# A change to a kernel

A Trainium2 kernel in Tile for eight cores. Each change is traced through the code before it is run; then its result is given, and at the end why.

## The inputs

From the reference program:

~~~python
kernel_name = 'mk_seq_postln_d1_jaxref_r8_39c0b5'
~~~

The reference program's inputs, by name, type and shape, before any split over the cores:

~~~text
L0_attn_x: bfloat16 [1, 2048, 128]
L0_attn_W_dq: bfloat16 [64, 128]
L0_attn_W_uq: bfloat16 [128, 64]
L0_attn_W_dkv: bfloat16 [64, 128]
L0_attn_W_uk: bfloat16 [128, 64]
L0_attn_W_uv: bfloat16 [128, 64]
L0_attn_W_o: bfloat16 [128, 128]
L0_ffn_w_router: bfloat16 [128, 8]
L0_ffn_wi: bfloat16 [8, 128, 512]
L0_ffn_wo: bfloat16 [8, 512, 128]
~~~

## The kernel

This version passes the check below.

~~~python
from concourse import mybir
import concourse.bass as bass
F32 = mybir.dt.float32
BF = mybir.dt.bfloat16
F16 = mybir.dt.float16
I32 = mybir.dt.int32
U32 = mybir.dt.uint32
ALU = mybir.AluOpType
AF = mybir.ActivationFunctionType
AX = mybir.AxisListType
ET = mybir.EngineType
RG = [list(range(8))]
SCALE = 8.0 ** -0.5
EPS = 1e-5
CAP = 80.0
HEAD = 155.0
TOP = 212.0
SAFE = 1e-30
def input_shard_spec():
    return {"L0_attn_W_o": (("core_a", "core_b", "hbm"), None)}
def exchange(tc, o, i, **k):
    with tc.collective(replica_groups=RG, shared_outs=[o], sems=1) as cc:
        (r,) = cc.sems
        inc = cc.remote_dma_broadcast_einops(o, i, remote_sem=r, **k)
        cc.wait_inc(r, inc, acquire=[o])
def kernel(tc, ins, outs):
    nc = tc.nc
    with tc.sbuf_pool(name="const", bufs=1) as cp, tc.sbuf_pool(name="work", bufs=1) as wp, \
            tc.psum_pool(name="ps", bufs=1) as ps:
        with tc.manual_schedule(engines={ET.PE, ET.Activation, ET.DVE}):
            body(tc, nc, ins, outs[0], cp, wp, ps)
def body(tc, nc, ins, out, cp, wp, ps):
    x = ins["L0_attn_x"]
    V_, A_, T_, G_ = nc.vector, nc.scalar, nc.tensor, nc.gpsimd
    def sb(shape, dt, name):
        return cp.tile(shape, dt, name=name)
    def tmp(shape, dt, name, bufs=2):
        return wp.tile(shape, dt, name=name, tag=name, bufs=bufs)
    cnt = [2]
    def bank(i):
        return ps.tile([128, 512], F32, name=f"bank{i}", tag=f"bank{i}", bufs=1, offset=2048 * i)
    def pair():
        i = cnt[0] % 3
        cnt[0] += 1
        return i
    def stile():
        i = pair()
        return ps.tile([128, 2, 512], F32, name=f"pair{i}", tag=f"pair{i}", bufs=1, offset=4096 * i)
    def stwo():
        i = pair()
        return bank(2 * i), bank(2 * i + 1)
    def mtile():
        return bank(7)
    iop = sb([128, 1], I32, "iop")
    ioc = sb([128, 128], F32, "ioc")
    wuq = sb([128, 64], BF, "wuq")
    wuk = sb([128, 64], BF, "wuk")
    wuv = sb([128, 64], BF, "wuv")
    wdq = sb([64, 128], BF, "wdq")
    wdkv = sb([64, 128], BF, "wdkv")
    wo_s = sb([16, 128], BF, "wo_s")
    xt = sb([128, 2, 8, 128], BF, "xt")
    warm = sb([128, 128], BF, "warm")
    A_.preload_act_table_set("natural_log_exp_and_others")
    nc.sync.dma_start(out=wuq[:], in_=ins["L0_attn_W_uq"][:, :])
    nc.sync.dma_start(out=wuk[:], in_=ins["L0_attn_W_uk"][:, :])
    nc.sync.dma_start(out=wdq[:], in_=ins["L0_attn_W_dq"][:, :])
    nc.sync.dma_start(out=wdkv[:], in_=ins["L0_attn_W_dkv"][:, :])
    for hf in range(2):
        nc.sync.dma_start(out=xt[:, hf], in_=x[0, 1024 * hf:1024 * hf + 1024, :].rearrange("(p j) c -> p j c", j=8))
    V_.memset(warm[:], 0.5)
    G_.iota(iop[:], [[0, 1]], base=0, channel_multiplier=1)
    G_.iota(ioc[:], [[1, 128]], base=0, channel_multiplier=0, allow_small_or_imprecise_dtypes=True)
    G_.dma_start(out=wo_s[:], in_=ins["L0_attn_W_o"][:, :])
    G_.dma_start(out=wuv[:], in_=ins["L0_attn_W_uv"][:, :])
    pid_v = V_.partition_id()
    pid_g = G_.partition_id()
    pid_s = nc.sync.partition_id()
    iopf = sb([128, 1], F32, "iopf")
    V_.tensor_copy(iopf[:], iop[:])
    idf = sb([128, 128], F32, "idf")
    V_.tensor_scalar(idf[:], ioc[:], iopf[:, 0:1], None, ALU.is_equal)
    idb = sb([128, 128], BF, "idb")
    V_.tensor_copy(idb[:], idf[:])
    PH = sb([128, 4, 32], F16, "PH")
    PL = sb([128, 4, 32], F16, "PL")
    G_.memset(PH[:], 0.0)
    G_.memset(PL[:], 0.0)
    wdqs = sb([64, 16], F32, "wdqs")
    G_.tensor_copy(wdqs[:], wdq[:, bass.ds(pid_g * 16, 16)])
    wdkv32 = sb([64, 128], F32, "wdkv32")
    G_.tensor_copy(wdkv32[:], wdkv[:])
    CP = sb([128, 4, 4, 128], F16, "CP")
    G_.memset(CP[:, 1], 0.0)
    V = sb([128, 16, 2, 9], F32, "V")
    G_.memset(V[:, :, :, 8:9], 1.0)
    qmi = sb([128, 1], I32, "qmi")
    V_.tensor_single_scalar(qmi[:], iop[:], 31, ALU.bitwise_and)
    qm = sb([128, 1], F32, "qm")
    V_.tensor_copy(qm[:], qmi[:])
    row0 = sb([128, 1], F32, "row0")
    t0 = sb([128, 1], F32, "t0")
    t1 = sb([128, 1], F32, "t1")
    mnk = sb([128, 1], F32, "mnk")
    mnq = sb([128, 1], F32, "mnq")
    idh = sb([128, 128], F16, "idh")
    hkm = sb([128, 2, 128], F16, "hkm")
    hm = sb([128, 2], F32, "hm")
    hbi = sb([128, 1], I32, "hbi")
    hb = sb([128, 1], F32, "hb")
    WSC = bank(6)
    def keep_warm(n, cols=512, dst=None):
        for _ in range(n):
            T_.matmul((WSC if dst is None else dst)[:, 0:cols], warm[:],
                      warm[:].unsqueeze(1).to_broadcast([128, cols // 128, 128]), start=True, stop=True)
    keep_warm(5)
    keep_warm(1, 128)
    m = mtile()
    T_.matmul(m[0:64, 0:128], wuq[:], idb[:], start=True, stop=True)
    T_.matmul(m[0:64, 128:192], wuq[:], wuk[:], start=True, stop=True)
    keep_warm(2)
    U = sb([64, 64], F32, "U")
    V_.tensor_copy(U[:], m[0:64, 128:192])
    uqs = sb([64, 16], BF, "uqs")
    V_.tensor_copy(uqs[:], m[0:64, bass.ds(pid_v * 16, 16)])
    V_.tensor_single_scalar(row0[:], qm[:], 0.0, ALU.is_equal)
    V_.tensor_single_scalar(t0[:], qm[:], 9.0, ALU.is_ge)
    V_.tensor_single_scalar(t1[:], qm[:], 17.0, ALU.is_ge)
    V_.tensor_single_scalar(hbi[:], iop[:], 5, ALU.logical_shift_right)
    V_.tensor_single_scalar(mnq[:], t1[:], -1.0, ALU.mult)
    V_.tensor_sub(mnk[:], t1[:], t0[:])
    V_.tensor_copy(hb[:], hbi[:])
    w = mtile()
    T_.matmul(w[0:64, 64:80], U[:], wdqs[:], start=True, stop=True)
    T_.matmul(w[:, 0:16], wdq[:], uqs[:], start=True, stop=True)
    keep_warm(1)
    kv = sb([64, 16], F32, "kv")
    V_.tensor_copy(kv[:], w[0:64, 64:80])
    V_.tensor_add(mnk[:], mnk[:], row0[:])
    for h in range(2):
        V_.tensor_single_scalar(hm[:, h:h + 1], hb[:], float(h), ALU.is_equal)
    V_.tensor_copy(idh[:], idf[:])
    T_.matmul(w[:, 16:32], wdkv32[:], kv[:], start=True, stop=True)
    w4 = w[:, 0:32].rearrange("p (g d) -> p g d", g=4).unsqueeze(2).to_broadcast([128, 4, 3, 8])
    PH4 = PH[:, :, 1:25].rearrange("p g (a d) -> p g a d", a=3)
    PL4 = PL[:, :, 1:25].rearrange("p g (a d) -> p g a d", a=3)
    V_.tensor_copy(PH4, w4)
    V_.tensor_tensor(PL4, w4, PH4, ALU.subtract)
    xT = sb([128, 2048], BF, "xT")
    def transpose_x(g, dst):
        hf, lo = g // 2, 64 * (g % 2)
        sv = dst.rearrange("c (p j) -> c j p", j=8)
        for j in range(8):
            T_.matmul(sv[:, j, :], xt[lo:lo + 64, hf, j, :], idb[lo:lo + 64, lo:lo + 64], start=True, stop=True)
    QA = sb([128, 2048], F16, "QA")
    KA = sb([128, 2048], F16, "KA")
    WT = {0: PH, 1: PL}
    def project(dst, qk, G):
        cols = slice(512 * G, 512 * G + 512)
        for n in range(2):
            for par in range(2):
                T_.matmul(dst[64 * par:64 * par + 64, :],
                          WT[n][:, 2 * qk:2 * qk + 2, :].rearrange("p h c -> p (h c)"), xT[:, cols],
                          start=n == 0, stop=n == 1)
    kxs = []
    def norm_a(blocks, nv):
        for n_, blk in enumerate(blocks):
            T_.matmul(nv[:, 32 * n_:32 * n_ + 32], xT[:, 128 * blk:128 * blk + 128], PH[:, :, 1:9],
                      start=True, stop=True)
    def norm_b(sq, nb):
        n2 = sb([128, 4, nb], F32, f"n2{len(kxs)}")
        V_.reduce_sum(n2[:].rearrange("p g b -> p b g"), sq[:].rearrange("p (b g d) -> p b g d", b=nb, g=4), axis=AX.X)
        return n2
    def norm_c(n2, nb, nv):
        T_.matmul(nv[0:2 * nb, 384:512], n2[:, 2:4, :].rearrange("p h b -> p (h b)"), idf[:], start=True, stop=True)
        km = tmp([24, 1], F32, "km")
        V_.reduce_max(km[0:2 * nb], nv[0:2 * nb, 384:512], axis=AX.X)
        return km
    def norm_d(km, nb, nv):
        T_.matmul(nv[:, 0:2 * nb], km[0:2 * nb, 0:1].to_broadcast([2 * nb, 128]), idf[0:2 * nb, 0:2 * nb],
                  start=True, stop=True)
        kx = sb([128, 2], F32, f"kx{len(kxs)}")
        V_.reduce_max(kx[:], nv[:, 0:2 * nb].rearrange("p (h b) -> p h b", h=2), axis=AX.X)
        if kxs:
            V_.tensor_tensor(kx[:], kx[:], kxs[-1][:], ALU.max)
        kxs.append(kx)
    def norm_e(n2, nb):
        b9 = tmp([128, 12, 2], F32, "b9")
        V_.scalar_tensor_tensor(b9[:, 0:nb], n2[:, 0:2, :].rearrange("p h b -> p b h"), 9.05,
                                kxs[-1][:].unsqueeze(1).to_broadcast([128, nb, 2]), ALU.mult, ALU.mult)
        bi = tmp([128, 12, 2], I32, "bi")
        V_.tensor_single_scalar(bi[:, 0:nb], b9[:, 0:nb].bitcast(I32), 1, ALU.logical_shift_right)
        bs = sb([128, nb, 2], I32, f"bs{len(kxs)}")
        V_.tensor_single_scalar(bs[:], bi[:, 0:nb], 0x1FC00000, ALU.add)
        return bs
    def sample(G, hq, dst):
        for i in range(1 if G == 0 else 0, 4):
            T_.matmul(dst[:, 128 * i:128 * i + 128], hq[:, 128 * i:128 * i + 128], hkm[:, :, 0:64],
                      start=True, stop=True)
    def sample0(hq, dst):
        T_.matmul(dst[:, 0:256], hq[:, 0:128], hkm[:].rearrange("p h k -> p (h k)"), start=True, stop=True)
        for h in range(2):
            T_.matmul(dst[:, 128 * h:128 * h + 128], idb[:], negm[:], start=False, stop=True, skip_group_check=True)
    def ref_max(cm, dst, i0):
        V_.reduce_max(cm[:, i0:4].rearrange("p i h -> p (i h)"),
                      dst[:, 128 * i0:512].rearrange("p (i h k) -> p (i h) k", i=4 - i0, h=2), axis=AX.X)
    def ref_place(G, cm, bs, b0):
        i0 = 1 if G == 0 else 0
        cr = tmp([128, 4, 2], F32, "cr")
        V_.scalar_tensor_tensor(cr[:, i0:4], bs[:].bitcast(F32)[:, b0 + i0:b0 + 4, :], -3 * (TOP + HEAD), cm[:, i0:4],
                                ALU.add, ALU.max)
        if i0:
            V_.tensor_copy(cr[:, 0, :], cm[:, 0, :])
        V_.tensor_scalar(CP[:, G].rearrange("p i (a h z) -> p i a h z", a=2, h=2)[:, :, :, :, 0],
                         cr[:].unsqueeze(2).to_broadcast([128, 4, 2, 2]), -1.0 / 3, -HEAD, ALU.mult, ALU.add)
    def place_ref(G, dst):
        for i in range(4):
            T_.matmul(dst[:, 128 * i:128 * i + 128], CP[:, G, i, :], idh[:], start=False, stop=True,
                      skip_group_check=True)
    def low(dst, hi, mn, src):
        V_.scalar_tensor_tensor(dst, hi, mn[:, 0:1], src, ALU.mult, ALU.add)
    def hik(dst, src, act):
        if act:
            A_.activation(dst, src, AF.Identity, bias=row0[:, 0:1])
        else:
            V_.tensor_scalar(dst, src, row0[:, 0:1], None, ALU.add)
    def hiq(dst, src, act):
        if act:
            A_.activation(dst, src, AF.Copy)
        else:
            V_.tensor_copy(dst, src)
    def qc(G):
        return slice(512 * G, 512 * G + 512)
    WVh = sb([128, 16], F16, "WVh")
    WVl = sb([128, 16], F16, "WVl")
    woT = sb([128, 16], BF, "woT")
    kvv = sb([64, 16], F32, "kvv")
    def value_weights_a(m):
        T_.matmul(m[:, 0:16], wo_s[:], idb[0:16, 0:16], start=True, stop=True)
        A_.activation(woT[:], m[:, 0:16], AF.Copy)
    def value_weights_b(m):
        T_.matmul(m[0:64, 16:32], wuv[:], woT[:], start=True, stop=True)
        A_.activation(kvv[:], m[0:64, 16:32], AF.Copy)
    def value_weights_c(m):
        T_.matmul(m[:, 32:48], wdkv32[:], kvv[:], start=True, stop=True)
        A_.activation(WVh[:], m[:, 32:48], AF.Copy)
        V_.tensor_tensor(WVl[:], m[:, 32:48], WVh[:], ALU.subtract)
    negm = sb([128, 128], BF, "negm")
    negT = sb([128, 128], BF, "negT")
    hk0 = sb([128, 512], F16, "hk0")
    hk1 = sb([128, 512], F16, "hk1")
    hq0 = sb([128, 512], F16, "hq0")
    hq1 = sb([128, 512], F16, "hq1")
    bk0, bq1, bx0, bx1, bx2, bx3 = bank(0), bank(1), bank(2), bank(3), bank(4), bank(5)
    nv = WSC
    transpose_x(0, bx0[:])
    A_.activation(xT[:, 0:512], bx0[:], AF.Copy)
    transpose_x(1, bx1[:])
    V_.tensor_copy(xT[:, 512:1024], bx1[:])
    bw = mtile()
    value_weights_a(bw)
    project(bk0[:], 1, 0)
    for h in range(2):
        A_.activation(hkm[:, h, :], bk0[:, 0:128], AF.Copy, scale=hm[:, h:h + 1])
    value_weights_b(bw)
    project(bq1[:], 0, 1)
    hiq(hq1[:], bq1[:], False)
    norm_a(range(8), nv)
    sq = sb([128, 256], F32, "sq8a")
    A_.activation(sq[:], nv[:, 0:256], AF.Square)
    n2 = norm_b(sq, 8)
    value_weights_c(bw)
    hik(hk0[:], bk0[:], True)
    ms = bank(3)
    sample(1, hq1, ms[:])
    km = norm_c(n2, 8, nv)
    cm1 = tmp([128, 4, 2], F32, "cm")
    ref_max(cm1, ms, 0)
    bk1 = bank(2)
    project(bk1[:], 1, 1)
    norm_d(km, 8, nv)
    bs = norm_e(n2, 8)
    ref_place(1, cm1, bs, 4)
    bq0 = WSC
    project(bq0[:], 0, 0)
    hiq(hq0[:], bq0[:], True)
    transpose_x(2, bx2[:])
    transpose_x(3, bx3[:])
    A_.activation(xT[:, 1024:1536], bx2[:], AF.Copy)
    A_.activation(xT[:, 1536:2048], bx3[:], AF.Copy)
    low(KA[:, qc(0)], hk0[:], mnk, bk0[:])
    hik(hk1[:], bk1[:], True)
    place_ref(1, bq1[:])
    low(QA[:, qc(1)], hq1[:], mnq, bq1[:])
    sel = sb([128, 18], F32, "sel")
    mT = sb([128, 128], F32, "mT")
    W15 = sb([128, 15, 128], BF, "W15")
    Wp = sb([128, 8, 128], BF, "Wp")
    onesb = sb([128, 128], BF, "onesb")
    epst = sb([128, 1], F32, "epst")
    wr = sb([128, 8], BF, "wr")
    wr32 = sb([128, 8], F32, "wr32")
    wrc = sb([128, 8], F32, "wrc")
    cen = sb([128, 128], F32, "cen")
    xo = sb([128, 2, 128], BF, "xo")
    wi = sb([128, 8, 512], BF, "wi")
    wo = sb([128, 8, 4, 128], BF, "wo")
    nc.sync.dma_start(out=xo[:], in_=x[0, :, :].rearrange("(T p r) c -> p T r c", T=2, r=8)[:, :, bass.ds(pid_s, 1), :])
    nc.sync.dma_start(out=wr[:], in_=ins["L0_ffn_w_router"][:, :])
    for hh in range(2):
        nc.sync.dma_start(out=wi[:, 4 * hh:4 * hh + 4, :],
                          in_=ins["L0_ffn_wi"][4 * hh:4 * hh + 4].rearrange("e h f -> h e f"))
        nc.sync.dma_start(out=wo[:, 4 * hh:4 * hh + 4, :, :],
                          in_=ins["L0_ffn_wo"][4 * hh:4 * hh + 4].rearrange("e (p f) h -> p e f h", f=4))
    G_.memset(CP[:, 0], 0.0)
    G_.tensor_scalar(negm[:], ioc[:], iopf[:, 0:1], -1e30, ALU.is_gt, ALU.mult)
    G_.tensor_scalar(negT[:], ioc[:], iopf[:, 0:1], -1e30, ALU.is_lt, ALU.mult)
    G_.tensor_scalar(mT[:], ioc[:], iopf[:, 0:1], None, ALU.is_ge)
    G_.memset(CP[:, 2:4], 0.0)
    G_.memset(epst[:], EPS)
    strict = sb([128, 128], BF, "strict")
    G_.tensor_scalar(strict[:], ioc[:], iopf[:, 0:1], None, ALU.is_gt)
    G_.tensor_copy(W15[:, 0:8, :], strict[:].unsqueeze(1).to_broadcast([128, 8, 128]))
    incl = sb([128, 128], BF, "incl")
    G_.tensor_copy(incl[:], mT[:])
    G_.tensor_copy(W15[:, 8:15, :], incl[:].unsqueeze(1).to_broadcast([128, 7, 128]))
    G_.tensor_copy(Wp[:].rearrange("p s q -> p (s q)"),
                   W15[:].rearrange("p s q -> p (s q)")[:, bass.ds(pid_g * 128, 1024)])
    G_.memset(onesb[:], 1.0)
    G_.tensor_copy(wr32[:], wr[:])
    G_.tensor_single_scalar(cen[:], idf[:], 1.0 / 128, ALU.subtract)
    tgt = sb([128, 1], F32, "tgt")
    def consts():
        V_.tensor_scalar(hbi[:], iop[:], 5, 1, ALU.logical_shift_right, ALU.bitwise_and)
        V_.tensor_copy(hb[:], hbi[:])
        V_.scalar_tensor_tensor(tgt[:], hb[:], 9.0, qm[:], ALU.mult, ALU.add)
        V_.scalar_tensor_tensor(tgt[:], t0[:], -100.0, tgt[:], ALU.mult, ALU.add)
        V_.tensor_scalar(sel[:], ioc[:, 0:18], tgt[:, 0:1], None, ALU.is_equal)
    def router_const():
        m = mtile()
        T_.matmul(m[:, 0:8], cen[:], wr32[:], start=True, stop=True)
        V_.tensor_copy(wrc[:], m[:, 0:8])
    def values(b0, nb, m=None):
        m = mtile() if m is None else m
        for n_ in range(nb):
            blk = b0 + n_
            for n, W_ in enumerate((WVh, WVl)):
                T_.matmul(m[:, 16 * n_:16 * n_ + 16], xT[:, 128 * blk:128 * blk + 128], W_[:], start=n == 0, stop=n == 1)
        V_.tensor_copy(V[:, b0:b0 + nb, :, 0:8], m[:, 0:16 * nb].rearrange("p (b h d) -> p b h d", b=nb, h=2))
    st = {}
    def late_q(G):
        m = mtile()
        project(m[:], 0, G)
        q32 = tmp([128, 512], F32, "q32")
        V_.tensor_copy(q32[:], m[:])
        hq_ = tmp([128, 512], F16, "hql")
        G_.tensor_copy(hq_[:], q32[:])
        G_.tensor_tensor(QA[:, qc(G)], hq_[:], mnq[:, 0:1].to_broadcast([128, 512]), ALU.mult)
        qp = sb([128, 512], F16, f"qp{G}")
        G_.tensor_tensor(qp[:], QA[:, qc(G)], q32[:], ALU.add)
        st["hq%d" % G], st["qp%d" % G] = hq_, qp
    def late_place(G):
        m = mtile()
        for i in range(4):
            T_.matmul(m[:, 128 * i:128 * i + 128], CP[:, G, i, :], idh[:], start=True, stop=True)
        V_.tensor_tensor(QA[:, qc(G)], m[:], st["qp%d" % G][:], ALU.add)
    def late_k(G):
        m = mtile()
        hk_ = tmp([128, 512], F16, "hkl", 1)
        project(m[:], 1, G)
        hik(hk_[:], m[:], False)
        low(KA[:, qc(G)], hk_[:], mnk, m[:])
    def late_sample(G, b0):
        cm = tmp([128, 4, 2], F32, "cm")
        m = mtile()
        sample(G, st["hq%d" % G], m[:])
        ref_max(cm, m, 0)
        ref_place(G, cm, st["bs8"], b0)
    def group0_a():
        cm = tmp([128, 4, 2], F32, "cm")
        m, m0 = mtile(), bank(3)
        sample(0, hq0, m[:])
        sample0(hq0, m0)
        ref_max(cm, m, 1)
        V_.reduce_max(cm[:, 0, :], m0[:, 0:256].rearrange("p (h k) -> p h k", h=2), axis=AX.X)
        ref_place(0, cm, bs, 0)
        low(KA[:, qc(1)], hk1[:], mnk, bk1[:])
    def group0_b():
        place_ref(0, bq0[:])
        low(QA[:, qc(0)], hq0[:], mnq, bq0[:])
    def norm8_a():
        m = mtile()
        norm_a(range(8, 16), m[:])
        nqk = tmp([128, 256], F32, "nqk")
        V_.tensor_copy(nqk[:], m[:, 0:256])
        sq = sb([128, 256], F32, "sq8b")
        G_.tensor_tensor(sq[:], nqk[:], nqk[:], ALU.mult)
        st["sq8"] = sq
    def norm8_c():
        st["n8"] = norm_b(st["sq8"], 8)
        st["km"] = norm_c(st["n8"], 8, mtile())
    def norm8_d():
        norm_d(st["km"], 8, mtile())
        st["bs8"] = norm_e(st["n8"], 8)
    st["yt"] = WSC
    def units(G):
        full = [[[(j, 0, 512, 0)], [(j + 1, 0, 512, 0)]] for j in range(0, 4 * G, 2)]
        return full + [[[(4 * G, 0, 512, 0)], [(4 * G + 1, 128, 384, 0)]],
                       [[(4 * G + 2, 256, 256, 0), (4 * G + 3, 384, 128, 256)]]]
    def scores(G, unit, exact=False):
        ts = [stile() for _ in unit]
        for t, tile_ in zip(ts, unit):
            for (j, off, wdt, col) in tile_:
                for h in range(2):
                    r = 32 * (2 * (j % 2) * (len(tile_) == 1) + h)
                    T_.matmul(t[:, h, col:col + wdt], KA[r:r + 32, 128 * j:128 * j + 128],
                              QA[r:r + 32, 512 * G + off:512 * G + off + wdt], start=True, stop=True)
                if (j == 0 and G == 0) or (exact and j >= 4 * G):
                    for h in range(2):
                        T_.matmul(t[:, h, col:col + 128], idb[:], negT[:], start=False, stop=True, skip_group_check=True)
        Ps = []
        for t, tile_ in zip(ts, unit):
            wtot = sum(c[2] for c in tile_)
            P = tmp([128, 2, 512], F32, "P", 9)
            A_.activation(P[:, :, 0:wtot], t[:, :, 0:wtot], AF.Exp, scale=SCALE)
            Ps.append(P)
        return Ps
    def mask(G, unit, Ps, last):
        for P, tile_ in zip(Ps, unit):
            for (j, off, wdt, col) in tile_:
                if j >= 4 * G and j > 0:
                    (V_ if last else G_).tensor_tensor(P[:, :, col:col + 128], P[:, :, col:col + 128],
                                                       mT[:].unsqueeze(1).to_broadcast([128, 2, 128]), ALU.mult)
    def pv(G, unit, Ps):
        yt = st["yt"]
        for P, tile_ in zip(Ps, unit):
            for (j, off, wdt, col) in tile_:
                for h in range(2):
                    r = 32 * (2 * (j % 2) + h)
                    T_.matmul(yt[r:r + 9, off:off + wdt], V[:, j, h, :], P[:, h, col:col + wdt],
                              start=j < 2, stop=j >= 4 * G + 2)
    Y = sb([128, 2, 8, 16], F32, "Y")
    def finish_a(G, last):
        ysb = tmp([128, 512], F32, "ysb")
        yt = st["yt"]
        if last:
            A_.activation(ysb[:], yt[:], AF.Copy)
        else:
            V_.tensor_copy(ysb[:], yt[:])
        if G == 1:
            V_.memset(yt[64:128, 0:128], 0.0)
        st["ysb"] = ysb
    okc = sb([128, 2], F32, "okc")
    def finish_b(G, exact=False):
        b = G % 2
        ysb = st["ysb"]
        m = mtile()
        mv = m[:, 0:144].rearrange("p (s c) -> p s c", s=8)
        yv = ysb[:].rearrange("p (t s) -> p s t", s=8)
        for a in range(2):
            for S in range(8):
                p0 = 64 * b + 32 * a
                T_.matmul(mv[p0:p0 + 32, S, :], yv[:, S, 32 * a:32 * a + 32], sel[:], start=True, stop=True)
        rng = slice(64 * b, 64 * b + 64)
        mvh = mv[rng].rearrange("p s (h c) -> p s h c", h=2)
        rec = tmp([128, 8, 2], F32, "rec")
        V_.reciprocal(rec[rng], mvh[:, :, :, 8])
        yn = tmp([128, 8, 16], F32, "yn")
        V_.tensor_tensor(yn[rng].rearrange("p s (h d) -> p s h d", h=2), mvh[:, :, :, 0:8],
                         rec[rng].unsqueeze(3).to_broadcast([64, 8, 2, 8]), ALU.mult)
        exchange(tc, Y[rng, G // 2], yn[rng], rearrange="R p S c -> S p R c")
        if not exact:
            ok = tmp([128, 8, 2], F32, "ok")
            V_.tensor_single_scalar(ok[rng], mvh[:, :, :, 8], SAFE, ALU.is_ge)
            V_.tensor_reduce(okc[rng, G // 2:G // 2 + 1], ok[rng].rearrange("p s h -> p (s h)"), axis=AX.X, op=ALU.min)
    def ln_stats(z, name):
        s6 = tmp([128, 6], F32, name + "s")
        V_.bn_stats(s6[:], z)
        mv = tmp([128, 2], F32, name + "m")
        V_.bn_aggr(mv[:], s6[:])
        lnv = tmp([128, 1], F32, name + "l")
        A_.activation(lnv[:], mv[:, 1:2], AF.Ln, bias=epst[:, 0:1])
        r = tmp([128, 1], F32, name + "r")
        A_.activation(r[:], lnv[:], AF.Exp, scale=-0.5)
        return mv, r
    def ln_apply(dst, z, mv, r):
        V_.tensor_scalar(dst, z, mv[:, 0:1], r[:, 0:1], ALU.subtract, ALU.mult)
    x1 = sb([128, 2, 128], F32, "x1")
    OUT = sb([128, 2, 128], BF, "OUT")
    ALLO = sb([128, 2, 8, 128], BF, "ALLO")
    mo = [dict(), dict()]
    def moe_z(T):
        z = tmp([128, 128], F32, "z")
        V_.tensor_add(z[:], Y[:, T].rearrange("p r c -> p (r c)"), xo[:, T, :])
        m = bank((7, 0)[T])
        T_.matmul(m[:, 0:128], z[:], idf[:], start=True, stop=True)
        mo[T].update(z=z, zm=m)
    def moe_zT(T):
        zT = tmp([128, 128], F32, "zT")
        V_.tensor_copy(zT[:], mo[T]["zm"][:, 0:128])
        m = bank((7, 1)[T])
        T_.matmul(m[:, 0:8], zT[:], wrc[:], start=True, stop=True)
        mo[T]["lgs"] = m
    def moe_route(T):
        lg = mo[T]["lgs"]
        mx = tmp([128, 8], F32, "mx")
        ix = tmp([128, 8], U32, "ix")
        V_.max_with_indices(mx[:], ix[:], lg[:, 0:8])
        ixf = tmp([128, 2], F32, "ixf")
        V_.tensor_copy(ixf[:], ix[:, 0:2])
        mk17 = tmp([128, 17], BF, "mk")
        mk = mk17[:, 0:16].rearrange("p (k e) -> p k e", k=2)
        V_.tensor_tensor(mk, ioc[:, 0:8].unsqueeze(1).to_broadcast([128, 2, 8]),
                         ixf[:].unsqueeze(2).to_broadcast([128, 2, 8]), ALU.is_equal)
        V_.tensor_tensor(mk17[:, 16:17], okc[:, 0:1], okc[:, T:T + 1], ALU.mult)
        MA = tmp([128, 8, 17], BF, "MA")
        exchange(tc, MA[:], mk17[:], repeat="R p c -> S p R c")
        mo[T]["lnm"], mo[T]["lnr"] = ln_stats(mo[T]["z"][:], "ln1")
        ln_apply(x1[:, T, :], mo[T]["z"][:], mo[T]["lnm"], mo[T]["lnr"])
        m = bank((7, 2)[T])
        T_.matmul(m[:, 0:128], x1[:, T, :], idf[:], start=True, stop=True)
        xTb = tmp([128, 128], BF, "xTb")
        if T == 1:
            A_.activation(xTb[:], m[:, 0:128], AF.Copy)
        else:
            V_.tensor_copy(xTb[:], m[:, 0:128])
        mo[T].update(MA=MA, mk=mk, mx=mx, xTb=xTb)
    def moe_gates(T):
        mx, mk, r = mo[T]["mx"], mo[T]["mk"], mo[T]["lnr"]
        nmx = tmp([128, 1], F32, "nmx")
        V_.tensor_scalar(nmx[:], mx[:, 0:1], r[:, 0:1], -1.0, ALU.mult, ALU.mult)
        ex = tmp([128, 8], F32, "ex")
        sm = tmp([128, 1], F32, "sm")
        A_.activation(ex[:], mx[:], AF.Exp, bias=nmx[:, 0:1], scale=r[:, 0:1], accum_out=sm[:])
        rs = tmp([128, 1], F32, "rs")
        V_.reciprocal(rs[:], sm[:])
        gt = tmp([128, 2], F32, "gt")
        V_.tensor_scalar(gt[:], ex[:, 0:2], rs[:, 0:1], None, ALU.mult)
        gm = tmp([128, 2, 8], F32, "gm")
        V_.tensor_tensor(gm[:], mk, gt[:].unsqueeze(2).to_broadcast([128, 2, 8]), ALU.mult)
        mo[T]["gm"] = gm
    bad = sb([1, 1], I32, "bad")
    def moe_pos(T):
        MA, gm = mo[T]["MA"], mo[T]["gm"]
        pos = mtile()
        for k in range(8):
            T_.matmul(pos[:, 0:16], Wp[:, k, :], MA[:, 7 - k, 0:16], start=k == 0, stop=False)
        for k in range(8):
            T_.matmul(pos[:, 8:16], onesb[:], MA[:, k, 0:8], start=False, stop=k == 7)
        if T == 1:
            for k in range(8):
                T_.matmul(pos[0:1, 16:17], onesb[:, 0:1], MA[:, k, 16:17], start=k == 0, stop=k == 7)
        cb2 = tmp([128, 16], F32, "cb2")
        V_.scalar_tensor_tensor(cb2[:], pos[:, 0:16], CAP, gm[:].rearrange("p k e -> p (k e)"), ALU.is_lt, ALU.mult)
        cb = tmp([128, 8], F32, "cb")
        V_.tensor_add(cb[:], cb2[:, 0:8], cb2[:, 8:16])
        mo[T]["cb"] = cb
        if T == 1:
            V_.tensor_scalar(bad[:], pos[0:1, 16:17], -1.0, 1024.0, ALU.mult, ALU.add)
    def ffn_in(T, e, hp, act):
        for f in range(4):
            T_.matmul(hp[:, 128 * f:128 * f + 128], wi[:, e, f::4], mo[T]["xTb"][:], start=True, stop=True)
        hT = tmp([128, 512], BF, "hT%d" % T, 6)
        if act:
            A_.activation(hT[:], hp, AF.Relu)
        else:
            V_.tensor_relu(hT[:], hp)
        mo[T]["h%d" % e] = hT
    def ffn_out(T, e, o):
        hT = mo[T]["h%d" % e]
        for f in range(4):
            T_.matmul(o, hT[:, 128 * f:128 * f + 128], wo[:, e, f, :], start=f == 0, stop=f == 3)
    def combine(T, e, o):
        if e == 0:
            mo[T]["acc"] = tmp([128, 128], F32, "acc")
        acc = mo[T]["acc"]
        V_.scalar_tensor_tensor(acc[:], o, mo[T]["cb"][:, e:e + 1], x1[:, T, :] if e == 0 else acc[:], ALU.mult, ALU.add)
    def moe_end(T):
        acc = mo[T]["acc"]
        mv, r = ln_stats(acc[:], "ln2")
        ln_apply(OUT[:, T, :], acc[:], mv, r)
        exchange(tc, ALLO[:, T], OUT[:, T, :], repeat="R p c -> S p R c")
        nc.sync.dma_start(out=out[0, 1024 * T:1024 * T + 1024, :].rearrange("(p r) c -> p (r c)", r=8),
                          in_=ALLO[:, T].rearrange("p r c -> p (r c)"))
    def ffn0_in(e):
        m = mtile()
        ffn_in(0, e, m[:], False)
    def ffn0_out(*es):
        m = mtile()
        for n_, e in enumerate(es):
            ffn_out(0, e, m[:, 128 * n_:128 * n_ + 128])
        for n_, e in enumerate(es):
            combine(0, e, m[:, 128 * n_:128 * n_ + 128])
    def ffn_all(T, between):
        Oa, Ob = bank(4), bank(5)
        hp = [bank(i)[:] for i in range(4)]
        def o1(e):
            return (Oa if e < 4 else Ob)[:, 128 * (e % 4):128 * (e % 4) + 128]
        for e in range(4):
            ffn_in(T, e, hp[e], e % 2 == 0)
        ffn_out(T, 0, o1(0))
        ffn_out(T, 1, o1(1))
        ffn_in(T, 4, hp[0], True)
        ffn_in(T, 5, hp[1], False)
        between()
        ffn_out(T, 2, o1(2))
        ffn_out(T, 3, o1(3))
        ffn_in(T, 6, hp[2], True)
        ffn_in(T, 7, hp[3], False)
        for e in range(4, 8):
            ffn_out(T, e, o1(e))
        cb = mo[T]["cb"]
        tt = tmp([128, 5, 128], F32, "tt", 1)
        t0_ = tmp([128, 128], F32, "t0_")
        for e in range(4):
            A_.activation(t0_[:] if e == 0 else tt[:, e - 1, :], o1(e), AF.Copy, scale=cb[:, e:e + 1])
        V_.scalar_tensor_tensor(tt[:, 3, :], o1(4), cb[:, 4:5], x1[:, T, :], ALU.mult, ALU.add)
        V_.scalar_tensor_tensor(tt[:, 4, :], o1(5), cb[:, 5:6], t0_[:], ALU.mult, ALU.add)
        V_.scalar_tensor_tensor(tt[:, 3, :], o1(6), cb[:, 6:7], tt[:, 3, :], ALU.mult, ALU.add)
        V_.scalar_tensor_tensor(tt[:, 4, :], o1(7), cb[:, 7:8], tt[:, 4, :], ALU.mult, ALU.add)
        acc = tmp([128, 128], F32, "acc")
        V_.reduce_sum(acc[:], tt[:].rearrange("p e c -> p c e"), axis=AX.X)
        mo[T]["acc"] = acc
    def L(f, *a):
        return lambda: f(*a)
    steps = [(G, u) for G in (1, 0, 2, 3) for u in units(G)]
    def warm0(n):
        return lambda: keep_warm(n, dst=WSC)
    fills = {
        0: ([group0_a], [L(values, 0, 8)]),
        1: ([group0_b], [L(late_q, 2)]),
        2: ([], [norm8_a]),
        3: ([], [norm8_c]),
        4: ([norm8_d], [consts]),
        5: ([L(late_sample, 2, 0)], [L(late_place, 2)]),
        6: ([L(finish_b, 1)], [L(late_k, 2)]),
        7: ([L(values, 8, 8)], [L(late_q, 3)]),
        8: ([L(finish_b, 0)], [L(late_sample, 3, 4)]),
        9: ([router_const], [L(late_place, 3)]),
        10: ([L(late_k, 3)], [L(moe_z, 0)]),
        11: ([L(moe_zT, 0)], [L(moe_route, 0)]),
        12: ([L(moe_gates, 0)], [L(ffn0_in, 0)]),
        13: ([L(ffn0_in, 1)], [L(moe_pos, 0)]),
        14: ([L(finish_b, 2)], [L(ffn0_out, 0, 1)]),
        15: ([L(ffn0_in, 2)], [L(ffn0_in, 3)]),
        16: ([L(ffn0_out, 2, 3)], [L(ffn0_in, 4)]),
        17: ([L(ffn0_in, 5)], [L(ffn0_out, 4, 5)]),
        18: ([L(ffn0_in, 6)], [L(ffn0_in, 7)]),
        19: ([L(ffn0_out, 6, 7)], []),
        20: ([], []),
    }
    N = len(steps)
    Pq = {}
    nxt = 0
    for k in range(N + 2):
        if k < N:
            Pq[k] = scores(*steps[k])
        if 0 < k <= N:
            p = k - 1
            mask(*steps[p], Pq[p], p >= N - 2)
        for f in fills.get(k, ([], []))[0]:
            f()
        while nxt < N and nxt + 2 <= k:
            G, u = steps[nxt]
            pv(G, u, Pq.pop(nxt))
            nxt += 1
            if nxt == N or steps[nxt][0] != G:
                finish_a(G, nxt == N)
        for f in fills.get(k, ([], []))[1]:
            f()
    finish_b(3)
    moe_end(0)
    moe_z(1)
    moe_zT(1)
    moe_route(1)
    moe_gates(1)
    ffn_all(1, L(moe_pos, 1))
    moe_end(1)
    flag = nc.values_load(bad[0:1, 0:1], min_val=0, max_val=1024)
    with tc.If(flag > 0):
        cm = sb([128, 4, 2, 5], F32, "cmx")
        for G in range(4):
            V_.memset(cm[:], -1e30)
            for i in range(4):
                q0 = 512 * G + 128 * i
                for n_, k0 in enumerate(range(0, q0 + 128, 512)):
                    wd = min(512, q0 + 128 - k0)
                    for h in range(2):
                        t = bank(h)
                        T_.matmul(t[:, 0:wd], QA[32 * h:32 * h + 32, q0:q0 + 128], KA[32 * h:32 * h + 32, k0:k0 + wd],
                                  start=True, stop=True)
                        if k0 + wd == q0 + 128:
                            T_.matmul(t[:, wd - 128:wd], idb[:], negm[:], start=False, stop=True,
                                      skip_group_check=True)
                        V_.reduce_max(cm[:, i, h, n_:n_ + 1], t[:, 0:wd], axis=AX.X)
            cr = tmp([128, 4, 2], F32, "cr")
            V_.reduce_max(cr[:], cm[:], axis=AX.X)
            V_.tensor_scalar(CP[:, G].rearrange("p i (a h z) -> p i a h z", a=2, h=2)[:, :, :, :, 0],
                             cr[:].unsqueeze(2).to_broadcast([128, 4, 2, 2]), -1.0, None, ALU.mult)
            m = mtile()
            for i in range(4):
                T_.matmul(m[:, 128 * i:128 * i + 128], CP[:, G, i, :], idh[:], start=True, stop=True)
            V_.tensor_tensor(QA[:, qc(G)], m[:], QA[:, qc(G)], ALU.add)
        for G in (1, 0, 2, 3):
            for unit in units(G):
                pv(G, unit, scores(G, unit, True))
            finish_a(G, False)
            finish_b(G, True)
        for T in range(2):
            moe_z(T)
            moe_zT(T)
            moe_route(T)
            moe_gates(T)
            ffn_all(T, L(moe_pos, T))
            moe_end(T)
~~~

## The check

Each version is built for the chip and then run in the instruction-level simulator with its race detector on. The run must end, and the outputs must be finite and agree with the reference within bounds. A version can fail by a data race, a semaphore race, a deadlock, NaN or inf, wrong values, a read of memory that it has not written, or a refusal by the build. The simulator fills memory that was never written with NaN and refuses most reads of bytes that still belong to an earlier tile. Tile gives a tile its slot at its first write; tiles of one tag take their slots in the order in which the code first writes them, while other ready work may be reordered; a deadlock over slots is found when the kernel is built. The race detector takes semaphore waits and drains, with what follows from them, as order. Queue order serves between TensorE's matmuls and transposes, except in the row-tile case below; on another engine it does not order a compute instruction's write after an earlier compute instruction's read, whatever the distance. It also counts as data races, when nothing orders them, two engines on one PSUM bank and 32-partition quadrant, reads included; two matmuls from different row tiles of one tiling mode into one bank and quadrant; and two Pool instructions in which different Q7 cores both read or both write the same 16 partitions, the cores being counted from each operand's start partition. A wait on an engine's compute instruction covers its earlier compute instructions. Most reads of SBUF or PSUM bytes last written under another tensor's name are refused, padding included.

## Change 1, to the kernel above

~~~diff
--- before.py
+++ after.py
@@ -394,7 +394,7 @@
         nqk = tmp([128, 256], F32, "nqk")
         V_.tensor_copy(nqk[:], m[:, 0:256])
         sq = sb([128, 256], F32, "sq8b")
-        G_.tensor_tensor(sq[:], nqk[:], nqk[:], ALU.mult)
+        V_.tensor_tensor(sq[:], nqk[:], nqk[:], ALU.mult)
         st["sq8"] = sq
     def norm8_c():
         st["n8"] = norm_b(st["sq8"], 8)
@@ -425,12 +425,12 @@
             A_.activation(P[:, :, 0:wtot], t[:, :, 0:wtot], AF.Exp, scale=SCALE)
             Ps.append(P)
         return Ps
-    def mask(G, unit, Ps, last):
+    def mask(G, unit, Ps):
         for P, tile_ in zip(Ps, unit):
             for (j, off, wdt, col) in tile_:
                 if j >= 4 * G and j > 0:
-                    (V_ if last else G_).tensor_tensor(P[:, :, col:col + 128], P[:, :, col:col + 128],
-                                                       mT[:].unsqueeze(1).to_broadcast([128, 2, 128]), ALU.mult)
+                    G_.tensor_tensor(P[:, :, col:col + 128], P[:, :, col:col + 128],
+                                     mT[:].unsqueeze(1).to_broadcast([128, 2, 128]), ALU.mult)
     def pv(G, unit, Ps):
         yt = st["yt"]
         for P, tile_ in zip(Ps, unit):
@@ -517,6 +517,8 @@
         exchange(tc, MA[:], mk17[:], repeat="R p c -> S p R c")
         mo[T]["lnm"], mo[T]["lnr"] = ln_stats(mo[T]["z"][:], "ln1")
         ln_apply(x1[:, T, :], mo[T]["z"][:], mo[T]["lnm"], mo[T]["lnr"])
+        mo[T].update(MA=MA, mk=mk, mx=mx)
+    def moe_x1T(T):
         m = bank((7, 2)[T])
         T_.matmul(m[:, 0:128], x1[:, T, :], idf[:], start=True, stop=True)
         xTb = tmp([128, 128], BF, "xTb")
@@ -524,7 +526,7 @@
             A_.activation(xTb[:], m[:, 0:128], AF.Copy)
         else:
             V_.tensor_copy(xTb[:], m[:, 0:128])
-        mo[T].update(MA=MA, mk=mk, mx=mx, xTb=xTb)
+        mo[T]["xTb"] = xTb
     def moe_gates(T):
         mx, mk, r = mo[T]["mx"], mo[T]["mk"], mo[T]["lnr"]
         nmx = tmp([128, 1], F32, "nmx")
@@ -630,34 +632,34 @@
         0: ([group0_a], [L(values, 0, 8)]),
         1: ([group0_b], [L(late_q, 2)]),
         2: ([], [norm8_a]),
-        3: ([], [norm8_c]),
-        4: ([norm8_d], [consts]),
-        5: ([L(late_sample, 2, 0)], [L(late_place, 2)]),
+        3: ([consts], [norm8_c]),
+        4: ([norm8_d], [L(late_sample, 2, 0)]),
+        5: ([L(late_place, 2)], []),
         6: ([L(finish_b, 1)], [L(late_k, 2)]),
-        7: ([L(values, 8, 8)], [L(late_q, 3)]),
-        8: ([L(finish_b, 0)], [L(late_sample, 3, 4)]),
-        9: ([router_const], [L(late_place, 3)]),
-        10: ([L(late_k, 3)], [L(moe_z, 0)]),
-        11: ([L(moe_zT, 0)], [L(moe_route, 0)]),
-        12: ([L(moe_gates, 0)], [L(ffn0_in, 0)]),
-        13: ([L(ffn0_in, 1)], [L(moe_pos, 0)]),
-        14: ([L(finish_b, 2)], [L(ffn0_out, 0, 1)]),
-        15: ([L(ffn0_in, 2)], [L(ffn0_in, 3)]),
-        16: ([L(ffn0_out, 2, 3)], [L(ffn0_in, 4)]),
-        17: ([L(ffn0_in, 5)], [L(ffn0_out, 4, 5)]),
-        18: ([L(ffn0_in, 6)], [L(ffn0_in, 7)]),
-        19: ([L(ffn0_out, 6, 7)], []),
-        20: ([], []),
+        7: ([router_const], [L(values, 8, 8)]),
+        8: ([L(finish_b, 0)], [L(late_q, 3)]),
+        9: ([], [L(moe_z, 0)]),
+        10: ([L(moe_zT, 0)], [L(moe_route, 0), L(late_sample, 3, 4)]),
+        11: ([L(late_place, 3)], [L(late_k, 3)]),
+        12: ([L(moe_x1T, 0)], [L(ffn0_in, 0)]),
+        13: ([L(moe_gates, 0)], [L(ffn0_in, 1)]),
+        14: ([L(finish_b, 2)], [L(moe_pos, 0)]),
+        15: ([L(ffn0_out, 0, 1)], [L(ffn0_in, 2)]),
+        16: ([L(ffn0_in, 3)], [L(ffn0_out, 2, 3)]),
+        17: ([L(ffn0_in, 4)], [L(ffn0_in, 5)]),
+        18: ([L(ffn0_out, 4, 5)], [L(ffn0_in, 6)]),
+        19: ([L(ffn0_in, 7)], [L(ffn0_out, 6, 7)]),
+        20: ([], [L(moe_end, 0)]),
     }
     N = len(steps)
     Pq = {}
     nxt = 0
     for k in range(N + 2):
         if k < N:
-            Pq[k] = scores(*steps[k])
-        if 0 < k <= N:
+            Pq[k] = scores(*steps[k], exact=k >= N - 2)
+        if 0 < k <= N - 2:
             p = k - 1
-            mask(*steps[p], Pq[p], p >= N - 2)
+            mask(*steps[p], Pq[p])
         for f in fills.get(k, ([], []))[0]:
             f()
         while nxt < N and nxt + 2 <= k:
@@ -669,10 +671,10 @@
         for f in fills.get(k, ([], []))[1]:
             f()
     finish_b(3)
-    moe_end(0)
     moe_z(1)
     moe_zT(1)
     moe_route(1)
+    moe_x1T(1)
     moe_gates(1)
     ffn_all(1, L(moe_pos, 1))
     moe_end(1)
@@ -710,6 +712,7 @@
             moe_z(T)
             moe_zT(T)
             moe_route(T)
+            moe_x1T(T)
             moe_gates(T)
             ffn_all(T, L(moe_pos, T))
             moe_end(T)
~~~

### Trace

1. The diff, hunk by hunk.
 - `norm8_a`: the square `sq8b` moves from `G_` to `V_`.
 - `mask`: the `last` argument goes, and every mask runs on Pool.
 - `moe_route`/`moe_x1T`: the x1 transpose (bank 7 or 2, tag `xTb`) becomes its own function.
 - `fills`: entries 3 to 20 are rearranged, moving many bank 7 tiles, and `moe_end(0)` enters at k=20.
 - Main loop: `exact=k >= N - 2`, and masks only while `k <= N - 2`.
 - Tail and `If` body: `moe_end(0)` leaves the tail, and `moe_x1T` is added in both.

2. `V_.tensor_tensor(sq[:], nqk[:], nqk[:], ALU.mult)` reads SBUF fp32 that `V_.tensor_copy(nqk[:], m[:, 0:256])` wrote just before on the same engine. The Trainium skill's VectorE page says that DVE queue order does not make such a read safe without a wait. Both are tracked tiles outside any critical section, so Tile emits that wait. Both inputs start at partition 0, so the operand rule is met. `norm_b` reads `sq8` at k=3, after the write.

3. Step count: `units(G)` has 2G+2 entries. G=1 gives 4 (steps 0–3), G=0 gives 2 (4–5), G=2 gives 6 (6–11) and G=3 gives 8 (12–19). So N=20, and `exact` holds at k=18 and 19. `mask` runs for k=1..18, thus p=0..17. Steps 18 and 19 hold the diagonal blocks 12–15, so each diagonal unit is masked exactly once.

4. Is the additive mask the right one? `negT` is `is_lt` times -1e30: entry [p,f] is -1e30 where f<p. With `idb` stationary, out[k,q] gains negT[k,q], which hides q<k. `mT` is `is_ge`, which keeps q>=k: the same set. The columns `t[:, h, col:col + 128]` are 0:128 for j=12, 13 and 14, and 256:384 for j=15. Offsets 0, 128, 256 and 384 put each diagonal block first in its piece. Exp of about -3.5e29 is zero, as at step 4, where the `j == 0 and G == 0` arm already uses it.

5. Do the flags survive two pieces in one bank at step 19? For h=0, j=14 writes columns 0:256 with start, and the mask adds on 0:128 with bits set. Then j=15 starts on 256:384, clearing the bank's bits but not its data, and its mask adds on 256:384, whose bits its own start write has just set. Columns 0:256 receive nothing later. Exp reads 0:384 of both banks, all written.

6. Are these writes a row-tile conflict? With two pieces in the tile, `r = 32 * h`: j=14 and j=15 use row tile 0 in bank h=0 and row tile 32 in bank h=1. The mask matmul has K=128, a different tiling mode with just one row tile. No two row tiles of one mode share a bank. The 128-row mode overlaps every row strip, and the skill's TensorE page has matmuls starting and ending in program order. At step 18, j=12 (rows 0, 32) and j=13 (rows 64, 96) have separate `stile()` pairs, so no bank is shared there.

7. Bank 7 by turn. k=3: norm_c. k=4: norm_d, late_sample(2). k=5: late_place(2). k=6: finish_b(1), late_k(2). k=7: router_const, values. k=8: finish_b(0), late_q(3). k=9: moe_z. k=10: moe_zT, then late_sample(3). Could late_sample take bank 7 before the logits are read? `V_.max_with_indices(mx[:], ix[:], lg[:, 0:8])` is in `moe_route(0)`, listed before late_sample, and route no longer writes a bank. The moe_z tile's last reader is the `zT` copy at k=10, before the zT matmul writes the next tile. Each tile is finished before its successor's first write, so the single slot has no cycle.

8. Producers of the late data. `bs8` comes from norm8_d at k=4, first list; late_sample(2) is in the second list. QA group 2 is placed at k=5, and step 6 reads it at k=6. KA group 2 is written at k=6 and first read at k=10 (j=8). V blocks 8–15 are written at k=7; pv of step 10 comes at k=12. `qp3` is made at k=8, CP[:, 3] at k=10, QA group 3 at k=11, read at k=12. KA group 3 is written at k=11 and read at k=18. `consts` at k=3 needs only `iop`, `qm`, `t0` and `ioc`; `sel` is first read at k=6.

9. MoE names. `wrc` is written at k=7 and read at k=10. `Y[:, 0]` needs finish_b(1) at k=6 and finish_b(0) at k=8; moe_z reads it at k=9 behind the acquire in `exchange`. Both halves of `okc[:, 0]` are written by k=8. Route stores MA, mk, mx and lnr; x1T sets `xTb` at k=12 before `ffn0_in(0)`. `gm` comes at k=13, moe_pos and `cb` at k=14, and the first combine at k=15. That combine makes `acc`; the last is at k=19, and `moe_end(0)` follows at k=20.

10. Rotating tags. `hT0` has six buffers. At most two or three are live in `fills`: 0 and 1 until k=15, 2 and 3 until k=16, 4 and 5 until k=18, 6 and 7 until k=19. `P` keeps nine slots with the same pv distance, nxt+2. `acc`, `xTb`, `gm`, `MA`, `lnm` and `lnr` have two buffers for two values of T. Nothing grows, so no space sum is needed.

11. Can the earlier `moe_end(0)` deadlock across cores? Its exchange now precedes finish_b(3)'s in every core's program. Its sources are `acc` and `epst`, neither depending on group 3. `ALLO[:, 0]` has no earlier local or remote use, and the out DMA reads it after the acquire. finish_b(2) at k=14 still uses ysb from finish_a at k=13. The internals of `tc.collective` are not printed, but each `exchange` call opens its own collective. The MA exchange at k=10 still falls between those of finish_b(0) and finish_b(2).

12. Tail: moe_z(1), zT, route, x1T, gates, ffn_all use banks 0, 1, 2 and then 0–5. x1T(1)'s ACT read of bank 2 precedes ffn_in's later tile of that tag. `xTb` is set before ffn_all in both the tail and the `If` body.

13. Forecast: no fault was found. The riskiest new access is step 19's mask matmul sharing a bank with two 32-row pieces; it closes on `r = 32 * (2 * (j % 2) * (len(tile_) == 1) + h)`, one row tile per bank, with the mask after its own start write. The remaining doubt is the unseen collective code under the new order. The version should pass.

Verdict before the run: it passes the check (chance of passing: 85 in 100).

### Result

The version passed the check.

## Why change 1 passed

A near version deadlocked:

~~~text
concourse.bass_interp.DeadlockException: Deadlock detected!
Tile bank7_732 (needed by I-733, InstMatmult from kernel.py::198) is waiting for a slot of tag 'bank7' (without tag= or offset=, a tile's tag is its name) of pool 'ps' (bufs=1); all of that tag's slots are held by bank7_725.
If the tiles on a line above must be live at the same time, raise bufs= for their tag or give some of them another tag.
If tiles on the same bytes must be live at the same time, give one of them other bytes, for example with offset= or a larger ring window.
Core 0, ins I-734, InstMatmult from kernel.py::198 deadlocked waiting for instruction I-733, InstMatmult from kernel.py::198 to start in instruction I-734
[cut]
~~~

From that version to this one:

~~~diff
--- before.py
+++ after.py
@@ -640,5 +640,5 @@
         8: ([L(finish_b, 0)], [L(late_q, 3)]),
         9: ([], [L(moe_z, 0)]),
-        10: ([L(moe_zT, 0)], [L(late_sample, 3, 4), L(moe_route, 0)]),
+        10: ([L(moe_zT, 0)], [L(moe_route, 0), L(late_sample, 3, 4)]),
         11: ([L(late_place, 3)], [L(late_k, 3)]),
         12: ([L(moe_x1T, 0)], [L(ffn0_in, 0)]),
~~~

The easiest place to break was k=10. Bank 7 has one slot (`bufs=1`), and `moe_zT(0)` leaves its logits in it: `mo[T]["lgs"] = m`. Their only reader is `V_.max_with_indices(mx[:], ix[:], lg[:, 0:8])` in `moe_route`. The version lists `[L(moe_route, 0), L(late_sample, 3, 4)]`, so that read is written before `sample(3, ...)` first writes the next bank 7 tile. Moving the x1 transpose into `moe_x1T` means that route takes no bank itself.

The near version differs only in that entry's order. There `late_sample`'s matmuls came first and needed the slot while the logits tile, still to be read, held it. The message says so: `bank7_732`, needed by a matmult, waits for a slot of tag `bank7`, "all of that tag's slots are held by bank7_725". It names no function, but its `kernel.py::198`, counted in the printed kernel, is the matmul in `sample`; with the one line that differs, the waiter is the group 3 sample tile and the holder the logits tile.

The rule comes from the message, the stated check and the kernel's `manual_schedule`: a tile takes its slot at its first write, and where the engines' order is fixed, the last read of a one-slot tag's holder must not be listed on its engine behind work that needs the next tile.

On a chip. No chip run of this version is shown, and a pass in the simulator leaves that open.

The trace in hindsight. Step 7 decided it: it asked whether late_sample could take bank 7 before the logits are read, and closed that on the order of the k=10 list, the very line by which the near version deadlocked.

Step 7's "k=5: late_place(2)" and the other turns agree with `fills` as far as it lists them. Step 10's "At most two or three are live" holds for `fills`: never more than two are there, as at k=13, 16, 17 and 19 (2 comes at k=15 after 0 and 1 go, 4 at k=17 after 2 and 3 go, and 6 at k=18 after 4 and 5 go).

Step 11 rested partly on unprinted collective code; the pass settles its open doubt about the earlier `moe_end(0)` exchange, and step 13's about the new order, in the simulator only.

To carry over. When fill work is reordered around a one-slot PSUM tag and a tile is written in one function and read in another, check that its last read is listed before the next tile of that tag is first written.
